# A change to a kernel

A Trainium2 kernel in raw Bass. Each change is traced through the code before it is run; then its result is given, and at the end why.

## The inputs

From the reference program:

~~~python
kernel_name = 'mk_prb_d1_jaxref_r4_24a59b'
_drawn_inputs = setup_inputs
def setup_inputs(seed: int=0):
    np.random.seed(seed)
    _w = jnp.asarray
    def _L0_attn_setup():
        import jax, jax.numpy as jnp
        import numpy as np
        H = 16
        key = jax.random.key(seed)
        ks = jax.random.split(key, 7)
        B, L, D, d = (1, 256, 256, 256 // H)
        s = 0.02
        return {'x': jax.random.normal(ks[0], (B, L, D), jnp.float32), 'Wq': jax.random.normal(ks[1], (D, D), jnp.float32) * s, 'Wk': jax.random.normal(ks[2], (D, D), jnp.float32) * s, 'Wv': jax.random.normal(ks[3], (D, D), jnp.float32) * s, 'Wo': jax.random.normal(ks[4], (D, D), jnp.float32) * s, 'gw': jax.random.normal(ks[5], (1, d), jnp.float32) * s, 'sw': jax.random.normal(ks[6], (1, d), jnp.float32) * s}
    _L0_attn_in = _L0_attn_setup()
    def _L0_ffn_setup():
        import jax, jax.numpy as jnp
        import numpy as np
        def _bitlinear(x, w_latent):
            scale = jax.lax.stop_gradient(jnp.clip(jnp.mean(jnp.abs(w_latent), axis=1, keepdims=True), 1e-05, None))
            tern = jnp.clip(jnp.round(w_latent / scale), -1.0, 1.0)
            w = w_latent + jax.lax.stop_gradient(tern - w_latent)
            return x @ (w * scale).T
        key = jax.random.key(seed)
        ks = jax.random.split(key, 6)
        dim, hidden, rank = (256, 1024, 16)
        B, S = (4, 1024)
        x = jax.random.normal(ks[0], (B, S, dim), dtype=jnp.float32)
        w_fc = 0.02 * jax.random.normal(ks[1], (hidden, dim), dtype=jnp.float32)
        w_proj = 0.02 * jax.random.normal(ks[2], (dim, hidden), dtype=jnp.float32)
        u = 0.02 * jax.random.normal(ks[3], (hidden, rank), dtype=jnp.float32)
        v = 0.02 * jax.random.normal(ks[4], (rank, dim), dtype=jnp.float32)
        fast_b = jax.random.normal(ks[5], (rank, rank), dtype=jnp.float32)
        gate = jnp.float32(0.05)
        return {'x': x, 'fast_b': fast_b, 'w_fc': w_fc, 'w_proj': w_proj, 'u': u, 'v': v, 'gate': gate}
    _L0_ffn_in = _L0_ffn_setup()
    _d = {'L0_attn_x': _L0_attn_in['x'], 'L0_attn_Wq': _L0_attn_in['Wq'], 'L0_attn_Wk': _L0_attn_in['Wk'], 'L0_attn_Wv': _L0_attn_in['Wv'], 'L0_attn_Wo': _L0_attn_in['Wo'], 'L0_attn_gw': _L0_attn_in['gw'], 'L0_attn_sw': _L0_attn_in['sw'], 'L0_ffn_fast_b': _L0_ffn_in['fast_b'], 'L0_ffn_w_fc': _L0_ffn_in['w_fc'], 'L0_ffn_w_proj': _L0_ffn_in['w_proj'], 'L0_ffn_u': _L0_ffn_in['u'], 'L0_ffn_v': _L0_ffn_in['v'], 'L0_ffn_gate': _L0_ffn_in['gate']}
    _x0 = _d['L0_attn_x']
    _d['L0_attn_x'] = jax.random.normal(jax.random.fold_in(jax.random.key(seed), 1), (8, 1024, 256), dtype=_x0.dtype)
    del _x0
    return _d
def setup_inputs(seed=0):
    import zlib
    import numpy as np
    out = dict(_drawn_inputs(seed))
    spreads = {}
    factors = {'L0_attn_Wq': 4.262,
     'L0_attn_Wk': 4.38,
     'L0_attn_Wv': 4.216,
     'L0_attn_Wo': 4.226,
     'L0_attn_gw': 8.0,
     'L0_attn_sw': 4.544,
     'L0_ffn_fast_b': 8.0,
     'L0_ffn_u': 8.0,
     'L0_ffn_v': 8.0,
     'L0_ffn_w_fc': 8.0}
    for name, (base, spread) in spreads.items():
        noise = np.random.default_rng([zlib.crc32(name.encode()), seed]).standard_normal(out[name].shape)
        drawn = base * np.exp(spread * noise) if base else spread * noise
        out[name] = jnp.asarray(drawn.astype(out[name].dtype))
    for name, factor in factors.items():
        out[name] = (out[name] * factor).astype(out[name].dtype)
    return out
~~~

## The kernel

This version passes the check below. Parts that the changes do not touch are left out, as marked.

~~~python
from contextlib import ExitStack
import numpy as np
import concourse.bass as bass
from concourse import mybir
F32 = mybir.dt.float32
F32R = mybir.dt.float32r
F16 = mybir.dt.float16
I32 = mybir.dt.int32
ALU = mybir.AluOpType
ACT = mybir.ActivationFunctionType
AX = mybir.AxisListType
P = 128
B, L, D = 8, 1024, 256
H, HD = 16, 16
HID = 1024
RANK = 16
KT = D // P
HT = HID // P
UNIT = 256
CH = UNIT // P
NU = L // UNIT
PAIRS = H // 2
LOGITS = D + RANK
# ... lines 24 to 32 stand in the diff
    return b + (u + k) // NU, (u + k) % NU
def exists(b):
    return not isinstance(b, int) or 0 <= b < B
def upto(b, u, per_unit, k):
    return (b * NU + u) * per_unit + k + 1
def started(value):
    return not isinstance(value, int) or value > 0
def gated_attention_ternary_ffn(nc, x, w_qk, w_qkvz_t, wo_t, gates, low_rank, w_fc, w_proj, shapes, out):
    x_v = x.rearrange("b l d -> (b l) d").rearrange("(t c p) d -> t p c d", c=CH, p=P)
    out_v = out.rearrange("b l d -> (b l) d").rearrange("(t c p) d -> t p c d", c=CH, p=P)
    with ExitStack() as ctx:
# ... lines 44 to 47 left out
        def sem(name):
            return ctx.enter_context(nc.semaphore(name))
# ... lines 50 to 55 left out
        ones = sb("ones", [P, P])
# ... lines 57 to 82 left out
        x_sb = sb("x_sb", [P, NU, CH, D])
        stats = sb("stats", [P, CH, 6])
        moments = sb("moments", [P, 2, CH, 2])
        neg_mean = sb("neg_mean", [P, 2, CH])
# ... lines 87 to 90 left out
        rstd = sb("rstd", [P, 2, CH])
        xn = sb("xn", [P, 2, CH, D])
        xt_h = sb("xt_h", [P, NU, CH, KT, P], F32R)
        z3 = sb("z3", [P, CH, P])
        z_stack = sb("z_stack", [P, NU, CH * P], F32R)
        xt_l = sb("xt_l", [P, NU, CH, KT, P], F32R)
        k_tok = sb("k_tok", [P, 2, CH, D])
        vg = sb("vg", [P, 2, CH, VG])
        q16 = sb("q16", [P, 2, KT, UNIT], F16)
        k16 = sb("k16", [P, 2, KT, UNIT], F16)
        k_stack = sb("k_stack", [P, 2, PAIRS, UNIT], F16)
        q_diag = sb("q_diag", [P, 2, PAIRS, 2, UNIT], F16)
        q_t = sb("q_t", [P, 2, KT, UNIT])
# ... lines 104 to 107 left out
        before = sb("before", [P, 2, CH, H])
# ... lines 109 to 112 left out
        write = sb("write", [P, 2, CH, H])
        decay_out = sb("decay_out", [P, CH, H])
        decay_rep = sb("decay_rep", [P, CH, D])
        decay_t = sb("decay_t", [P, 2, CH, KT, P])
# ... lines 117 to 119 left out
        state_diag = sb("state_diag", [P, KT, P])
# ... lines 121 to 137 left out
        front_a = psum("front_a")
        front_b = psum("front_b")
# ... lines 140 to 144 left out
        z_h_done = sem("z_h_done")
        z_l_done = sem("z_l_done")
        x_loaded = [sem(f"x_loaded{i}") for i in range(NU)]
# ... lines 148 to 152 left out
        zeroed = sem("zeroed")
# ... lines 154 to 157 left out
        wtok_h_done = sem("wtok_h_done")
# ... lines 159 to 172 stand in the diff
        k_tok_done = sem("k_tok_done")
# ... lines 174 to 184 left out
        log_c_done = sem("log_c_done")
        decay_done = sem("decay_done")
        write_step = sem("write_step")
        write_done = sem("write_done")
        decay_out_done = sem("decay_out_done")
        decay_rep_done = sem("decay_rep_done")
        decay_t_done = sem("decay_t_done")
        v_pad_done = sem("v_pad_done")
# ... lines 193 to 195 left out
        attn_full = sem("attn_full")
        attn_done = sem("attn_done")
        state_done = sem("state_done")
        state_diag_done = sem("state_diag_done")
# ... lines 200 to 203 left out
        sq_done = sem("sq_done")
# ... lines 205 to 223 left out
        def heads_bc(ap, n):
            return ap.unsqueeze(len(ap.shape)).to_broadcast([*ap.shape, n])
        def v_heads(par, c, first, count):
            flat = v_pad[:, par, c].rearrange("p h x -> p (h x)")[:, first * 2 * HD:(first + count) * 2 * HD]
            return flat.rearrange("p (g s e) -> p g s e", s=4, e=HD)[:, :, 0:4:3, :]
        block = ctx.enter_context(nc.Block())
        @block.sync
        def _(sp):
# ... lines 232 to 237 left out
            def store(b, u):
                if not exists(b):
                    return
                sp.wait_ge(y_out_done, upto(b, u, 1, 0))
                sp.dma_start(out_v[b * NU + u], y_out[:, u % 2]).then_inc(stored[u % 2], 16)
            def stack_queries(b, u):
# ... lines 244 to 252 left out
                for s in range(2):
                    for n, part in enumerate((0, 1, 0, 1)):
                        rows = slice(64 * s + HD * n, 64 * s + HD * (n + 1))
                        sp.dma_start(q_diag[rows, par, :, s, :],
                                     q16[64 * s:64 * s + 64, part]).then_inc(q_stacked[par], 16)
            def stack_keys(b, u):
# ... lines 259 to 265 left out
                for s in range(2):
                    for n, part in enumerate((0, 0, 1, 1)):
                        rows = slice(64 * s + HD * n, 64 * s + HD * (n + 1))
# ... lines 269 to 279 stand in the diff
                lanes = shapes[:, 2 * P:3 * P].rearrange("(g s e) n -> s e g n", g=4, s=2)[s]
                sp.dma_start(state_mask[64 * s:64 * s + 64, :], lanes).then_inc(heads_loaded, 16)
            sp.dma_start(w_stage[:, :, 0:2 * D + LOGITS],
# ... lines 283 to 294 left out
            for u in range(NU):
                slot(B - 1, u)
            slot(B, 0)
            for par in range(2):
# ... lines 299 to 355 stand in the diff
                if exists(pb):
                    pool.wait_ge(y_full, upto(pb, pu, 1, 0))
# ... lines 358 to 368 stand in the diff
                pool.wait_ge(y_scaled_done, upto(b, u, 1, 0))
                pb, pu = unit_after(b, u, -2)
                if exists(pb):
                    pool.wait_ge(stored[u % 2], (pb * (NU // 2) + pu // 2 + 1) * 16)
                nc.gpsimd.tensor_tensor(y_out[:, u % 2], y_scaled[:, u % 2], x_sb[:, u],
# ... lines 374 to 388 stand in the diff
                last.then_inc(below_done, 1)
# ... lines 390 to 397 stand in the diff
            below(fc_nat, HT, fc_scale, fc_below)
            pool.wait_ge(setup_v, V_PJ_SCALES)
            below(pj_nat, KT, pj_scale, pj_below)
            pool.wait_ge(zeroed, 5)
# ... lines 402 to 404 left out
            with pool.Fori(1, B - 1) as b:
                for u in range(NU):
                    slot(b, u)
            for u in range(NU):
                slot(B - 1, u)
# ... lines 410 to 418 stand in the diff
                par = u % 2
# ... lines 420 to 422 left out
                nc.scalar.activation(guess[:, par], log_var[:, par], ACT.Exp, scale=-0.5).then_inc(guess_done, 1)
# ... lines 424 to 475 stand in the diff
                act.wait_ge(vg_done, upto(b, u, CH, CH - 1))
                pb, pu = unit_after(b, u, -1)
# ... lines 478 to 481 left out
            def gate_log(b, u):
                if not exists(b):
                    return
# ... lines 485 to 498 stand in the diff
                act.wait_ge(log_c_done, upto(b, u, 1, 0))
                pb, pu = unit_after(b, u, -1)
                if exists(pb):
                    act.wait_ge(decay_out_done, upto(pb, pu, 1, 0))
                nc.scalar.activation(decay[:], log_c[:], ACT.Exp, scale=-1.0).then_inc(decay_done, 1)
# ... lines 504 to 521 stand in the diff
                for i in range(2):
                    half = slice(i * UNIT, (i + 1) * UNIT)
                    last = nc.scalar.activation(sq[:, n, half], relu[:, n, half], ACT.Square,
                                                scale=fc_scale[:, 0, 2 * q + i:2 * q + i + 1])
# ... lines 526 to 547 stand in the diff
                last.then_inc(abs_sums_done, 1)
            def token_weights_high():
                for t in range(KT):
# ... lines 551 to 553 left out
                    nc.scalar.activation(wtok_h[:, t, 2 * D:], w_stage[:, t, 2 * D:],
                                         ACT.Copy).then_inc(wtok_h_done, 1)
            def fc_taken(i):
                act.wait_ge(ffn_fill, FC_FILL[i] + 1)
                nc.scalar.activation(wfc_t[:, i // 2, 512 * (i % 2):512 * (i % 2) + 512], fc_banks[i][:],
                                     ACT.Copy).then_inc(ffn_taken, 1)
            def rank_high(i):
                act.wait_ge(ffn_fill, RANK_FILL[i] + 1)
                nc.scalar.activation(rank_w[:, 512 * i:512 * i + 512], score_bank[i][:],
                                     ACT.Copy).then_inc(ffn_taken, 1)
            def proj_taken(i):
                act.wait_ge(ffn_fill, PROJ_FILL[i] + 1)
                nc.scalar.activation(wproj_t[:, 2 * i:2 * i + 2, :],
                                     proj_banks[i][:].rearrange("p (t n) -> p t n", t=2),
                                     ACT.Copy).then_inc(ffn_taken, 1)
            def set_up():
                first, second = (0, 0), (0, 1)
# ... lines 571 to 574 left out
                act.wait_ge(abs_sums_done, 1)
# ... lines 576 to 582 stand in the diff
                values_gates(*first, 1)
                gate_exp(*first)
                gate_log(*first)
# ... lines 586 to 613 left out
        def _(dve):
# ... lines 615 to 681 left out
            def set_up():
                first, second = (0, 0), (0, 1)
# ... lines 684 to 720 left out
                waits_for_stats(*second)
                moments_of(*second)
# ... lines 723 to 729 stand in the diff
# ... lines 730 to 737 left out
            def stats_of(b, u):
# ... lines 739 to 741 left out
                for c in range(CH):
                    last = nc.vector.bn_stats(stats[:, c], x_sb[:, u, c])
                last.then_inc(stats_done, 1)
            def waits_for_stats(b, u):
# ... lines 746 to 751 stand in the diff
                for c in range(CH):
                    last = nc.vector.bn_aggr(moments[:, u % 2, c], stats[:, c])
                last.then_inc(moments_done, 1)
            def scalars_of(b, u):
                if not exists(b):
                    return
                par = u % 2
                pb, pu = unit_after(b, u, -2)
                if exists(pb):
                    dve.wait_ge(xn_done, upto(pb, pu, CH, CH - 1))
                dve.wait_ge(moments_done, upto(b, u, 1, 0))
                nc.vector.tensor_scalar(neg_mean[:, par], moments[:, par, :, 0], -1.0, None, ALU.mult)
                nc.vector.tensor_scalar(var_eps[:, par], moments[:, par, :, 1], EPS, None,
                                        ALU.add).then_inc(ln_ready, 1)
            def refine_rstd(b, u):
# ... lines 767 to 780 left out
            def xt_low(b, u):
                if not exists(b):
                    return
                dve.wait_ge(xt_h_done, upto(b, u, 1, 0))
                nc.vector.tensor_tensor(xt_l[:, u], front_a[:].rearrange("p (c t n) -> p c t n", c=CH, t=KT),
                                        xt_h[:, u].bitcast(F32), ALU.subtract).then_inc(xt_l_done, 1)
# ... lines 787 to 793 left out
            def keys_low(b, u):
                if not exists(b):
                    return
                dve.wait_ge(k16_h_done, upto(b, u, 1, 0))
                nc.vector.tensor_tensor(k16[:, 1], front_a[:].rearrange("p (t n) -> p t n", t=KT), k16[:, 0],
                                        ALU.subtract).then_inc(k16_l_done, 1)
            def dens(b, u):
# ... lines 801 to 808 left out
                nc.vector.tensor_scalar(write_den[:], exp_neg[:, :, H:2 * H], 1.0, None,
                                        ALU.add).then_inc(dens_done, 1)
            def sums_before(b, u):
# ... lines 812 to 817 left out
                nc.vector.tensor_tensor(before[:, par, 1], before[:, par, 0], log_den[:, 0],
                                        ALU.add).then_inc(before_step, 1)
# ... lines 820 to 822 left out
                else:
                    nc.vector.tensor_tensor(before[:, 1 - par, 0], before[:, par, 1], log_den[:, 1],
                                            ALU.add).then_inc(before_step, 1)
# ... lines 826 to 832 stand in the diff
                nc.vector.tensor_scalar(log_c[:], front_a[:, 0:CH * H].rearrange("p (c h) -> p c h", c=CH), 30.0, -30.0,
                                        ALU.min, ALU.max).then_inc(log_c_done, 1)
            def z_low(b, u):
                if not exists(b):
                    return
# ... lines 838 to 844 stand in the diff
                dve.wait_ge(decay_done, upto(b, u, 1, 0))
                nc.vector.scalar_tensor_tensor(out=write_full[:], in0=decay[:], scalar=1e-6, in1=write_den[:],
                                               op0=ALU.add, op1=ALU.mult).then_inc(write_step, 1)
                dve.wait_ge(write_step, upto(b, u, 2, 0))
                nc.vector.reciprocal(write_rec[:], write_full[:]).then_inc(write_step, 1)
                pb, pu = unit_after(b, u, -2)
                if exists(pb):
                    dve.wait_ge(v_pad_done, upto(pb, pu, CH, CH - 1))
# ... lines 853 to 858 stand in the diff
                nc.vector.scalar_tensor_tensor(out=decay_out[:], in0=decay[:], scalar=1e-6,
                                               in1=unscale[:].unsqueeze(1).to_broadcast([P, CH, H]),
                                               op0=ALU.add, op1=ALU.mult).then_inc(decay_out_done, 1)
            def mask(b, u, c, g):
                if not exists(b):
                    return
                dve.wait_ge(score_full, upto(b, u, 4 * CH, 4 * c + g))
                if started(upto(b, u, CH, c) - CH):
                    dve.wait_ge(values_done, upto(b, u, CH, c) - CH)
# ... lines 868 to 877 stand in the diff
                    dve.wait_ge(state_diag_done, upto(b, u, CH, c) - 1)
                if (u, c) == (0, 0):
                    nc.vector.tensor_copy(state[:], update).then_inc(state_done, 1)
                else:
# ... lines 882 to 894 stand in the diff
                dve.wait_ge(sq_done, upto(b, u, 4, q))
# ... lines 896 to 901 stand in the diff
            def scale_y(b, u):
                if not exists(b):
                    return
                dve.wait_ge(y_full, upto(b, u, 1, 0))
                pb, pu = unit_after(b, u, -2)
                if exists(pb):
                    dve.wait_ge(y_out_done, upto(pb, pu, 1, 0))
                nc.vector.tensor_tensor(y_scaled[:, u % 2], y_bank[:].rearrange("p (c n) -> p c n", c=CH),
                                        proj_scale[:].unsqueeze(1).to_broadcast([P, CH, D]),
                                        ALU.mult).then_inc(y_scaled_done, 1)
            def slot(b, u):
# ... lines 913 to 946 stand in the diff
            with dve.Fori(1, B - 1) as b:
                for u in range(NU):
# ... lines 949 to 953 left out
        def _(pe):
# ... lines 955 to 998 left out
            def set_up():
                first, second = (0, 0), (0, 1)
# ... lines 1001 to 1025 left out
            def tokens_t(b, u):
# ... lines 1027 to 1029 left out
                if exists(pb):
                    pe.wait_ge(log_c_done, upto(pb, pu, 1, 0))
                    pe.wait_ge(z_l_done, upto(pb, pu, 1, 0))
                for c in range(CH):
                    pe.wait_ge(xn_done, upto(b, u, CH, c))
# ... lines 1035 to 1041 stand in the diff
                    for lhs, rhs in ((xt_h, wtok_h), (xt_h, wtok_l), (xt_l, wtok_h)):
                        last = mm(place, lhs[:, u, c, t], rhs[:, t, cols:cols + width],
                                  start=(first and n == 0), stop=(final and n == 3 * KT - 1), skip_group_check=True)
                        n += 1
                return last
            def queries_t(b, u):
# ... lines 1048 to 1053 left out
                for o in range(KT):
                    n = 0
                    for t in range(KT):
                        for w, xs in ((wtok_h, xt_h), (wtok_l, xt_h), (wtok_h, xt_l)):
# ... lines 1058 to 1071 stand in the diff
                if c == 0:
# ... lines 1073 to 1079 stand in the diff
                pe.wait_ge(k_tok_done, upto(b, u, 1, 0))
                for t in range(KT):
# ... lines 1082 to 1088 stand in the diff
                pe.wait_ge(k16_l_done, upto(b, u, 1, 0))
                pe.wait_ge(before_step, upto(b, u, 2, 0))
                cum = front_a[:, 0:CH * H]
                mm(cum, causal_sb, log_den[:].rearrange("p c h -> p (c h)"), start=True, stop=False)
                mm(cum, ones[:], before[:, u % 2].rearrange("p c h -> p (c h)"), start=False, stop=True)
# ... lines 1094 to 1100 stand in the diff
                pe.wait_ge(vg_done, upto(b, u, CH, 1))
                pe.wait_ge(decay_rep_done, upto(b, u, 1, 0))
                for c in range(CH):
# ... lines 1104 to 1110 stand in the diff
                par = u % 2
# ... lines 1112 to 1121 left out
            def state_update(b, u, c):
                if not exists(b):
                    return
                par = u % 2
                pe.wait_ge(v_pad_done, upto(b, u, CH, c))
                if started(upto(b, u, CH, c) - 1):
                    pe.wait_ge(attn_done, upto(b, u, CH, c) - 1)
                for t in range(KT):
                    mm(attn_bank[:, (2 + t) * P:(3 + t) * P], k_tok[:, par, c, t * P:t * P + P],
                       v_heads(par, c, t * H // KT, H // KT), start=(t == 0), stop=False, skip_group_check=True)
# ... lines 1132 to 1156 left out
            def hidden(b, u, q):
                if not exists(b):
                    return
                bank = hid_bank[q % 2]
# ... lines 1161 to 1172 left out
            def projected(b, u, q):
# ... lines 1174 to 1187 left out
            def attn_projected(b, u):
# ... lines 1189 to 1194 left out
                for c in range(CH):
                    for t in range(KT):
                        for lhs, rhs in ((attn_h, wo_h), (attn_h, wo_l), (attn_l, wo_h)):
                            last = mm(y_bank[:, c * D:(c + 1) * D], lhs[:, par, c, t], rhs[:, t],
                                      start=False, stop=True, skip_group_check=True)
# ... lines 1200 to 1236 stand in the diff
                    pe.wait_ge(setup_v, V_PROJ_SCALE)
# ... lines 1238 to 1280 left out
~~~

## The check

Each version is built for the chip and then run in the instruction-level simulator with its race detector on. The run must end, and the outputs must be finite and agree with the reference within bounds. A version can fail by a data race, a semaphore race, a deadlock, NaN or inf, wrong values, a read of memory that it has not written, or a refusal by the build. The simulator fills memory that was never written with NaN and refuses most reads of bytes that still belong to an earlier tile.

## Change 1, to the kernel above

~~~diff
--- before.py
+++ after.py
@@ -24,9 +24,6 @@
 VG = LOGITS + 2 * H
 WTOK = 2 * D + VG
 EPS = 1e-5
-(XT, QT, KP, VG0, KT_, VG1, CUM, GCT) = range(8)
-FILLS = 8
-FRONT_A = (XT, KP, KT_, CUM)
 PART = 4
 STACK_DMAS = 2 * PART
 def unit_after(b, u, k):
@@ -159,14 +156,22 @@
         ffn_fill = sem("ffn_fill")
         ffn_taken = sem("ffn_taken")
         stats_done = sem("stats_done")
+        stats_seen = sem("stats_seen")
         moments_done = sem("moments_done")
         ln_ready = sem("ln_ready")
         log_var_done = sem("log_var_done")
         guess_done = sem("guess_done")
         newton_step = sem("newton_step")
         rstd_done = sem("rstd_done")
+        xn_begun = sem("xn_begun")
         xn_done = sem("xn_done")
-        front_full = sem("front_full")
+        xt_full = sem("xt_full")
+        q_full = sem("q_full")
+        k_full = sem("k_full")
+        vg_full = sem("vg_full")
+        kt_full = sem("kt_full")
+        cum_full = sem("cum_full")
+        decay_full = sem("decay_full")
         xt_h_done = sem("xt_h_done")
         xt_l_done = sem("xt_l_done")
         vg_done = sem("vg_done")
@@ -269,11 +274,11 @@
                         sp.dma_start(k_stack[rows, par],
                                      k16[64 * s:64 * s + 64, part]).then_inc(k_stacked[par], 16)
             def slot(b, u):
-                nxt = unit_after(b, u, 1)
+                nxt, prev = unit_after(b, u, 1), unit_after(b, u, -1)
                 stack_queries(*nxt)
                 stack_keys(*nxt)
                 load(*unit_after(b, u, 3))
-                store(*unit_after(b, u, -1))
+                store(*prev)
             load(0, 0)
             sp.dma_start(shapes_sb[:], shapes).then_inc(heads_loaded, 16)
             for s in range(2):
@@ -299,57 +304,63 @@
                 sp.wait_ge(stored[par], 16 * B * NU // 2)
         @block.gpsimd
         def _(pool):
-            def waits_to_normalise(b, u):
+            def normalise(b, u, c):
                 if not exists(b):
                     return
                 pool.wait_ge(rstd_done, upto(b, u, 1, 0))
-                if started(upto(b, u, FILLS, XT) - 2 * FILLS):
-                    pool.wait_ge(front_full, upto(b, u, FILLS, XT) - 2 * FILLS)
-            def normalise(b, u):
-                if not exists(b):
-                    return
-                for c in range(CH):
-                    nc.gpsimd.tensor_scalar(xn[:, u % 2, c], x_sb[:, u, c], neg_mean[:, u % 2, c:c + 1],
-                                            rstd[:, u % 2, c:c + 1], ALU.add, ALU.mult).then_inc(xn_done, 1)
+                pb, pu = unit_after(b, u, -2)
+                if exists(pb):
+                    pool.wait_ge(xt_full, upto(pb, pu, 1, 0))
+                pool.sem_inc(xn_begun, 1)
+                nc.gpsimd.tensor_scalar(xn[:, u % 2, c], x_sb[:, u, c], neg_mean[:, u % 2, c:c + 1],
+                                        rstd[:, u % 2, c:c + 1], ALU.add, ALU.mult).then_inc(xn_done, 1)
             def repeat_z(b, u):
                 if not exists(b):
                     return
                 pool.wait_ge(vg_done, upto(b, u, CH, CH - 1))
-                if started(upto(b, u, FILLS, CUM) - FILLS):
-                    pool.wait_ge(front_full, upto(b, u, FILLS, CUM) - FILLS)
+                pb, pu = unit_after(b, u, -1)
+                if exists(pb):
+                    pool.wait_ge(cum_full, upto(pb, pu, 1, 0))
                 nc.gpsimd.tensor_tensor(z3[:, :, 0:3 * RANK].rearrange("p c (s k) -> p c s k", s=3),
                                         vg[:, u % 2, :, D:LOGITS].unsqueeze(2).to_broadcast([P, CH, 3, RANK]),
                                         ones[:, 0:CH * 3 * RANK].rearrange("p (c s k) -> p c s k", c=CH, s=3),
                                         ALU.mult).then_inc(z3_done, 1)
-            def values_and_decay(b, u):
+            def weigh_values(b, u, c):
                 if not exists(b):
                     return
                 par = u % 2
                 pool.wait_ge(write_done, upto(b, u, 1, 0))
-                pool.wait_ge(vg_done, upto(b, u, CH, CH - 1))
+                pool.wait_ge(vg_done, upto(b, u, CH, c))
                 pb, pu = unit_after(b, u, -2)
                 if exists(pb):
                     pool.wait_ge(attn_full, upto(pb, pu, CH, CH - 1))
-                for c in range(CH):
-                    if c == CH - 1:
-                        pool.wait_ge(decay_out_done, upto(b, u, 1, 0))
-                        if started(upto(b, u, FILLS, GCT) - FILLS):
-                            pool.wait_ge(front_full, upto(b, u, FILLS, GCT) - FILLS)
-                    val = vg[:, par, c, 0:D].rearrange("p (g s e) -> p g s e", s=2, e=HD)
-                    fac = heads_bc(write[:, par, c], HD).rearrange("p (g s) e -> p g s e", s=2)
-                    nc.gpsimd.tensor_tensor(v_heads(par, c, 0, H), val, fac, ALU.mult).then_inc(v_pad_done, 1)
-                nc.gpsimd.tensor_scalar(decay_rep[:].rearrange("p c (h e) -> p (c h) e", e=HD),
-                                        heads_bc(decay_out[:].rearrange("p c h -> p (c h)"), HD), 1.0, 1.0,
-                                        ALU.mult, ALU.mult).then_inc(decay_rep_done, 1)
+                val = vg[:, par, c, 0:D].rearrange("p (g s e) -> p g s e", s=2, e=HD)
+                fac = heads_bc(write[:, par, c], HD).rearrange("p (g s) e -> p g s e", s=2)
+                nc.gpsimd.tensor_tensor(v_heads(par, c, 0, H), val, fac, ALU.mult).then_inc(v_pad_done, 1)
+            def repeat_decay(b, u):
+                if not exists(b):
+                    return
+                pool.wait_ge(decay_out_done, upto(b, u, 1, 0))
+                pb, pu = unit_after(b, u, -1)
+                if exists(pb):
+                    pool.wait_ge(decay_full, upto(pb, pu, 1, 0))
+                nc.gpsimd.tensor_tensor(decay_rep[:].rearrange("p c (h e) -> p (c h) e", e=HD),
+                                        heads_bc(decay_out[:].rearrange("p c h -> p (c h)"), HD),
+                                        ones[:, 0:HD].unsqueeze(1).to_broadcast([P, CH * H, HD]),
+                                        ALU.mult).then_inc(decay_rep_done, 1)
             def diagonal_state(b, u, c):
                 if not exists(b):
                     return
+                if (u, c) == (NU - 1, CH - 1):
+                    pool.wait_ge(zeroed, 3)
                 pool.wait_ge(state_done, upto(b, u, CH, c))
-                if (u, c) != (NU - 1, CH - 1):
+                if (u, c) == (NU - 1, CH - 1):
+                    nc.gpsimd.memset(state_diag[:], 0.0).then_inc(state_diag_done, 1)
+                else:
                     nc.gpsimd.tensor_tensor(state_diag[:], state[:],
                                             state_mask[:].unsqueeze(1).to_broadcast([P, KT, P]),
                                             ALU.mult).then_inc(state_diag_done, 1)
-            def attn_parts(b, u, c):
+            def attn_high(b, u, c):
                 if not exists(b):
                     return
                 pb, pu = unit_after(b, u, -2)
@@ -358,11 +369,12 @@
                 pool.wait_ge(attn_done, upto(b, u, CH, c))
                 nc.gpsimd.tensor_tensor(attn_h[:, u % 2, c], attn[:, c], ones[:].unsqueeze(1).to_broadcast([P, KT, P]),
                                         ALU.mult).then_inc(attn_h_done, 1)
+            def attn_low(b, u, c):
+                if not exists(b):
+                    return
                 pool.wait_ge(attn_h_done, upto(b, u, CH, c))
                 nc.gpsimd.tensor_tensor(attn_l[:, u % 2, c], attn[:, c], attn_h[:, u % 2, c].bitcast(F32),
                                         ALU.subtract).then_inc(attn_l_done, 1)
-                if (u, c) == (NU - 1, CH - 1):
-                    nc.gpsimd.memset(state_diag[:], 0.0).then_inc(state_diag_done, 1)
             def residual(b, u):
                 if not exists(b):
                     return
@@ -374,15 +386,19 @@
                                         ALU.add).then_inc(y_out_done, 1)
             def slot(b, u):
                 nxt, prev, after = unit_after(b, u, 1), unit_after(b, u, -1), unit_after(b, u, 2)
+                attn_high(b, u, 0)
                 repeat_z(*nxt)
+                normalise(*after, 0)
                 diagonal_state(b, u, 0)
-                attn_parts(b, u, 0)
-                waits_to_normalise(*after)
-                values_and_decay(*nxt)
-                normalise(*after)
+                normalise(*after, 1)
+                repeat_decay(*nxt)
+                attn_high(b, u, 1)
+                residual(*prev)
+                attn_low(b, u, 0)
+                weigh_values(*nxt, 0)
                 diagonal_state(b, u, 1)
-                attn_parts(b, u, 1)
-                residual(*prev)
+                weigh_values(*nxt, 1)
+                attn_low(b, u, 1)
             def below(nat, tiles, scales, low):
                 for t in range(tiles):
                     last = nc.gpsimd.tensor_scalar(low[:, t], nat[:, t], scales[:, 2, t:t + 1], None, ALU.is_lt)
@@ -390,8 +406,8 @@
             nc.gpsimd.memset(state_diag[:], 0.0).then_inc(zeroed, 1)
             nc.gpsimd.memset(ones[:], 1.0).then_inc(zeroed, 1)
             nc.gpsimd.memset(z3[:], 0.0).then_inc(zeroed, 1)
-            waits_to_normalise(0, 0)
-            normalise(0, 0)
+            normalise(0, 0, 0)
+            normalise(0, 0, 1)
             nc.gpsimd.memset(v_pad[:], 0.0).then_inc(zeroed, 1)
             nc.gpsimd.memset(q_diag[:], 0.0).then_inc(zeroed, 1)
             pool.wait_ge(setup_v, V_FC_SCALES)
@@ -410,9 +426,6 @@
             slot(B, 0)
         @block.scalar
         def _(act):
-            def filled(b, u, fill):
-                act.wait_ge(front_full, upto(b, u, FILLS, fill))
-                return front_a if fill in FRONT_A else front_b
             def rstd_guess(b, u):
                 if not exists(b):
                     return
@@ -424,52 +437,56 @@
             def xt_high(b, u):
                 if not exists(b):
                     return
-                bank = filled(b, u, XT)
+                act.wait_ge(xt_full, upto(b, u, 1, 0))
                 pb, pu = unit_after(b, u, -NU)
                 if exists(pb):
                     act.wait_ge(hid_full, upto(pb, pu, 4, 3))
-                nc.scalar.activation(xt_h[:, u], bank[:].rearrange("p (c t n) -> p c t n", c=CH, t=KT),
+                nc.scalar.activation(xt_h[:, u], front_a[:].rearrange("p (c t n) -> p c t n", c=CH, t=KT),
                                      ACT.Copy).then_inc(xt_h_done, 1)
-            def query_t(b, u):
-                if not exists(b):
-                    return
-                bank = filled(b, u, QT)
+            def queries_high(b, u):
+                if not exists(b):
+                    return
+                act.wait_ge(q_full, upto(b, u, 1, 0))
                 pb, pu = unit_after(b, u, -1)
                 if exists(pb):
                     act.wait_ge(q_stacked[1 - u % 2], stacked_upto(pb, pu))
-                nc.scalar.activation(q16[:, 0], bank[:].rearrange("p (t n) -> p t n", t=KT),
+                nc.scalar.activation(q16[:, 0], front_b[:].rearrange("p (t n) -> p t n", t=KT),
                                      ACT.Copy).then_inc(q16_h_done, 1)
+            def queries_full(b, u):
+                if not exists(b):
+                    return
+                act.wait_ge(q_full, upto(b, u, 1, 0))
                 pb, pu = unit_after(b, u, -2)
                 if exists(pb):
                     act.wait_ge(attn_full, upto(pb, pu, CH, CH - 1))
-                nc.scalar.activation(q_t[:, u % 2], bank[:].rearrange("p (t n) -> p t n", t=KT),
+                nc.scalar.activation(q_t[:, u % 2], front_b[:].rearrange("p (t n) -> p t n", t=KT),
                                      ACT.Copy).then_inc(q_t_done, 1)
             def keys(b, u):
                 if not exists(b):
                     return
-                bank = filled(b, u, KP)
+                act.wait_ge(k_full, upto(b, u, 1, 0))
                 pb, pu = unit_after(b, u, -2)
                 if exists(pb):
                     act.wait_ge(attn_full, upto(pb, pu, CH, CH - 1))
-                nc.scalar.activation(k_tok[:, u % 2], bank[:].rearrange("p (c n) -> p c n", c=CH),
+                nc.scalar.activation(k_tok[:, u % 2], front_a[:].rearrange("p (c n) -> p c n", c=CH),
                                      ACT.Copy).then_inc(k_tok_done, 1)
             def keys_high(b, u):
                 if not exists(b):
                     return
-                bank = filled(b, u, KT_)
+                act.wait_ge(kt_full, upto(b, u, 1, 0))
                 pb, pu = unit_after(b, u, -1)
                 if exists(pb):
                     act.wait_ge(k_stacked[1 - u % 2], stacked_upto(pb, pu))
-                nc.scalar.activation(k16[:, 0], bank[:].rearrange("p (t n) -> p t n", t=KT),
+                nc.scalar.activation(k16[:, 0], front_a[:].rearrange("p (t n) -> p t n", t=KT),
                                      ACT.Copy).then_inc(k16_h_done, 1)
             def values_gates(b, u, c):
                 if not exists(b):
                     return
-                bank = filled(b, u, [VG0, VG1][c])
+                act.wait_ge(vg_full, upto(b, u, CH, c))
                 pb, pu = unit_after(b, u, -2)
                 if exists(pb):
                     act.wait_ge(v_pad_done, upto(pb, pu, CH, CH - 1))
-                nc.scalar.activation(vg[:, u % 2, c], bank[:, 0:VG], ACT.Copy).then_inc(vg_done, 1)
+                nc.scalar.activation(vg[:, u % 2, c], front_b[:, 0:VG], ACT.Copy).then_inc(vg_done, 1)
             def gate_exp(b, u):
                 if not exists(b):
                     return
@@ -485,14 +502,15 @@
                 act.wait_ge(dens_done, upto(b, u, 2, 1))
                 pb, pu = unit_after(b, u, -1)
                 if exists(pb):
-                    act.wait_ge(front_full, upto(pb, pu, FILLS, CUM))
+                    act.wait_ge(cum_full, upto(pb, pu, 1, 0))
                     act.wait_ge(before_step, upto(pb, pu, 2, 1))
                 nc.scalar.activation(log_den[:], gate_den[:], ACT.Ln).then_inc(log_den_done, 1)
             def z_high(b, u):
                 if not exists(b):
                     return
-                bank = filled(b, u, CUM)
-                nc.scalar.activation(z_stack[:, u], bank[:, CH * H:CH * H + CH * P], ACT.Copy).then_inc(z_h_done, 1)
+                act.wait_ge(cum_full, upto(b, u, 1, 0))
+                act.wait_ge(log_c_done, upto(b, u, 1, 0))
+                nc.scalar.activation(z_stack[:, u], front_a[:, CH * H:CH * H + CH * P], ACT.Copy).then_inc(z_h_done, 1)
             def decay_exp(b, u):
                 if not exists(b):
                     return
@@ -504,18 +522,24 @@
             def decay_transposed(b, u):
                 if not exists(b):
                     return
-                bank = filled(b, u, GCT)
+                act.wait_ge(decay_full, upto(b, u, 1, 0))
                 pb, pu = unit_after(b, u, -2)
                 if exists(pb):
                     act.wait_ge(attn_done, upto(pb, pu, CH, CH - 1))
-                nc.scalar.activation(decay_t[:, u % 2], bank[:].rearrange("p (c t n) -> p c t n", c=CH, t=KT),
+                nc.scalar.activation(decay_t[:, u % 2], front_b[:].rearrange("p (c t n) -> p c t n", c=CH, t=KT),
                                      ACT.Copy).then_inc(decay_t_done, 1)
-            def squares(b, u, q):
+            def rectified(b, u, q):
                 if not exists(b):
                     return
                 n = q % 2
                 act.wait_ge(hid_full, upto(b, u, 4, q))
+                if started(upto(b, u, 4, q) - 2):
+                    act.wait_ge(sq_done, upto(b, u, 4, q) - 2)
                 nc.scalar.activation(relu[:, n], hid_bank[n][:], ACT.Relu).then_inc(relu_done, 1)
+            def squares(b, u, q):
+                if not exists(b):
+                    return
+                n = q % 2
                 if started(upto(b, u, 4, q) - 2):
                     act.wait_ge(sq_l_done, upto(b, u, 4, q) - 2)
                 act.wait_ge(relu_done, upto(b, u, 4, q))
@@ -526,22 +550,27 @@
                 last.then_inc(sq_done, 1)
             def slot(b, u):
                 nxt, prev, after = unit_after(b, u, 1), unit_after(b, u, -1), unit_after(b, u, 2)
-                query_t(*nxt)
+                rectified(*prev, 0)
+                squares(*prev, 0)
+                queries_high(*nxt)
+                queries_full(*nxt)
+                rectified(*prev, 1)
+                squares(*prev, 1)
+                rectified(*prev, 2)
+                squares(*prev, 2)
                 keys(*nxt)
-                squares(*prev, 0)
                 values_gates(*nxt, 0)
-                squares(*prev, 1)
                 keys_high(*nxt)
+                rectified(*prev, 3)
+                squares(*prev, 3)
                 values_gates(*nxt, 1)
                 gate_exp(*nxt)
                 gate_log(*nxt)
-                squares(*prev, 2)
                 rstd_guess(*after)
                 decay_exp(*nxt)
                 z_high(*nxt)
-                squares(*prev, 3)
+                xt_high(*after)
                 decay_transposed(*nxt)
-                xt_high(*after)
             def abs_sums(nat, tiles, scales, scratch):
                 for t in range(tiles):
                     last = nc.scalar.activation(scratch[:, t], nat[:, t], ACT.Abs, accum_out=scales[:, 0, t:t + 1])
@@ -576,7 +605,8 @@
                 abs_sums(pj_nat, KT, pj_scale, pj_below)
                 xt_high(*first)
                 token_weights_high()
-                query_t(*first)
+                queries_high(*first)
+                queries_full(*first)
                 keys(*first)
                 values_gates(*first, 0)
                 keys_high(*first)
@@ -723,7 +753,8 @@
                 scalars_of(*second)
                 clip_log(*first)
                 refine_rstd(*second)
-                decays(*first)
+                write_factors(*first)
+                decay_output(*first)
                 z_low(*first)
                 dve.wait_ge(below_done, 2)
                 ternary(pj_nat, KT, pj_scale, pj_below)
@@ -746,6 +777,7 @@
                 if not exists(b):
                     return
                 dve.wait_ge(stats_done, upto(b, u, 1, 0))
+                dve.sem_inc(stats_seen, 1)
             def moments_of(b, u):
                 if not exists(b):
                     return
@@ -826,7 +858,7 @@
             def clip_log(b, u):
                 if not exists(b):
                     return
-                dve.wait_ge(front_full, upto(b, u, FILLS, CUM))
+                dve.wait_ge(cum_full, upto(b, u, 1, 0))
                 pb, pu = unit_after(b, u, -1)
                 if exists(pb):
                     dve.wait_ge(decay_done, upto(pb, pu, 1, 0))
@@ -838,7 +870,7 @@
                 dve.wait_ge(z_h_done, upto(b, u, 1, 0))
                 nc.vector.tensor_tensor(z_stack[0:RANK, u], front_a[0:RANK, CH * H:CH * H + CH * P],
                                         z_stack[0:RANK, u].bitcast(F32), ALU.subtract).then_inc(z_l_done, 1)
-            def decays(b, u):
+            def write_factors(b, u):
                 if not exists(b):
                     return
                 par = u % 2
@@ -853,6 +885,10 @@
                 dve.wait_ge(write_step, upto(b, u, 2, 1))
                 nc.vector.tensor_tensor(write[:, par], write_rec[:], vg[:, par, :, LOGITS + H:VG],
                                         ALU.mult).then_inc(write_done, 1)
+            def decay_output(b, u):
+                if not exists(b):
+                    return
+                dve.wait_ge(decay_done, upto(b, u, 1, 0))
                 pb, pu = unit_after(b, u, -1)
                 if exists(pb):
                     dve.wait_ge(decay_rep_done, upto(pb, pu, 1, 0))
@@ -868,10 +904,9 @@
                 nc.vector.tensor_tensor(masked[:, c, g].rearrange("p (h n) -> p h n", h=4),
                                         score_bank[g % 2][:].rearrange("p (h n) -> p h n", h=4),
                                         causal_sb.unsqueeze(1).to_broadcast([P, 4, P]), ALU.mult).then_inc(mask_done, 1)
-            def chunk_out(b, u, c):
-                if not exists(b):
-                    return
-                par = u % 2
+            def carry_state(b, u, c):
+                if not exists(b):
+                    return
                 dve.wait_ge(attn_full, upto(b, u, CH, c))
                 update = attn_bank[:, 2 * P:4 * P].rearrange("p (t n) -> p t n", t=KT)
                 if started(upto(b, u, CH, c) - 1):
@@ -882,13 +917,18 @@
                     if started(upto(b, u, CH, c) - 1):
                         dve.wait_ge(state_done, upto(b, u, CH, c) - 1)
                     nc.vector.tensor_tensor(state[:], state[:], update, ALU.add).then_inc(state_done, 1)
+            def chunk_out(b, u, c):
+                if not exists(b):
+                    return
+                par = u % 2
+                dve.wait_ge(attn_full, upto(b, u, CH, c))
                 dve.wait_ge(decay_t_done, upto(b, u, 1, 0))
                 pb, pu = unit_after(b, u, -1)
                 if exists(pb):
                     dve.wait_ge(attn_l_done, upto(pb, pu, CH, c))
                 nc.vector.tensor_tensor(attn[:, c], attn_bank[:, 0:2 * P].rearrange("p (t n) -> p t n", t=KT),
                                         decay_t[:, par, c], ALU.mult).then_inc(attn_done, 1)
-            def split_squares(b, u, q):
+            def squares_high(b, u, q):
                 if not exists(b):
                     return
                 n = q % 2
@@ -896,6 +936,10 @@
                 if started(upto(b, u, 4, q) - 4):
                     dve.wait_ge(proj_done, upto(b, u, 4, q) - 4)
                 nc.vector.tensor_copy(sq_h[:, q], sq[:, n]).then_inc(sq_h_done, 1)
+            def squares_low(b, u, q):
+                if not exists(b):
+                    return
+                n = q % 2
                 dve.wait_ge(sq_h_done, upto(b, u, 4, q))
                 nc.vector.tensor_tensor(sq_l[:, q], sq[:, n], sq_h[:, q].bitcast(F32),
                                         ALU.subtract).then_inc(sq_l_done, 1)
@@ -913,34 +957,41 @@
                 nxt, prev, after = unit_after(b, u, 1), unit_after(b, u, -1), unit_after(b, u, 2)
                 mask(b, u, 0, 0)
                 mask(b, u, 0, 1)
+                squares_high(*prev, 0)
+                mask(b, u, 0, 2)
                 queries_low(*nxt)
-                mask(b, u, 0, 2)
                 mask(b, u, 0, 3)
+                squares_low(*prev, 0)
+                squares_high(*prev, 1)
+                mask(b, u, 1, 0)
                 stats_of(*after)
-                split_squares(*prev, 0)
+                squares_high(*prev, 2)
+                waits_for_stats(*after)
+                moments_of(*after)
+                squares_low(*prev, 1)
+                squares_low(*prev, 2)
+                carry_state(b, u, 0)
                 keys_low(*nxt)
                 chunk_out(b, u, 0)
+                scalars_of(*after)
+                squares_high(*prev, 3)
                 dens(*nxt)
-                waits_for_stats(*after)
-                mask(b, u, 1, 0)
-                moments_of(*after)
+                squares_low(*prev, 3)
+                refine_rstd(*after)
+                sums_before(*nxt)
                 mask(b, u, 1, 1)
-                scalars_of(*after)
-                sums_before(*nxt)
-                split_squares(*prev, 1)
                 mask(b, u, 1, 2)
+                clip_log(*nxt)
                 mask(b, u, 1, 3)
-                clip_log(*nxt)
-                refine_rstd(*after)
-                decays(*nxt)
+                decay_output(*nxt)
                 z_low(*nxt)
-                split_squares(*prev, 2)
-                split_squares(*prev, 3)
+                scale_y(*prev)
+                write_factors(*nxt)
+                xt_low(*after)
+                carry_state(b, u, 1)
+                chunk_out(b, u, 1)
                 if isinstance(b, int) and (b, u) == (0, 0):
                     output_weights()
-                chunk_out(b, u, 1)
-                xt_low(*after)
-                scale_y(*prev)
             set_up()
             for u in range(NU):
                 slot(0, u)
@@ -1035,7 +1086,7 @@
                     for t in range(KT):
                         at = (c * KT + t) * P
                         last = nc.tensor.transpose(front_a[:, at:at + P], xn[:, u % 2, c, t * P:t * P + P], ident_sb)
-                last.then_inc(front_full, 1)
+                last.then_inc(xt_full, 1)
             def token_product(place, u, c, cols, width, first, final):
                 n = 0
                 for t in range(KT):
@@ -1058,14 +1109,14 @@
                             last = mm(front_b[:, o * UNIT:(o + 1) * UNIT], w[:, t, o * P:o * P + P], xs[:, u, :, t],
                                       start=(o == n == 0), stop=(n == 3 * KT - 1), skip_group_check=True)
                             n += 1
-                last.then_inc(front_full, 1)
+                last.then_inc(q_full, 1)
             def keys(b, u):
                 if not exists(b):
                     return
                 pe.wait_ge(xt_l_done, upto(b, u, 1, 0))
                 for c in range(CH):
                     last = token_product(front_a[:, c * D:(c + 1) * D], u, c, D, D, c == 0, True)
-                last.then_inc(front_full, 1)
+                last.then_inc(k_full, 1)
             def values_gates(b, u, c):
                 if not exists(b):
                     return
@@ -1073,7 +1124,7 @@
                     pe.wait_ge(q16_l_done, upto(b, u, 1, 0))
                 else:
                     pe.wait_ge(vg_done, upto(b, u, CH, 0))
-                token_product(front_b[:, 0:VG], u, c, 2 * D, VG, True, True).then_inc(front_full, 1)
+                token_product(front_b[:, 0:VG], u, c, 2 * D, VG, True, True).then_inc(vg_full, 1)
             def keys_t(b, u):
                 if not exists(b):
                     return
@@ -1082,7 +1133,7 @@
                     for c in range(CH):
                         at = t * UNIT + c * P
                         last = nc.tensor.transpose(front_a[:, at:at + P], k_tok[:, u % 2, c, t * P:t * P + P], ident_sb)
-                last.then_inc(front_full, 1)
+                last.then_inc(kt_full, 1)
             def cumulate(b, u):
                 if not exists(b):
                     return
@@ -1094,7 +1145,7 @@
                 pe.wait_ge(z3_done, upto(b, u, 1, 0))
                 for c in range(CH):
                     last = nc.tensor.transpose(front_a[:, CH * H + c * P:CH * H + c * P + P], z3[:, c], ident_sb)
-                last.then_inc(front_full, 1)
+                last.then_inc(cum_full, 1)
             def decay_rows(b, u):
                 if not exists(b):
                     return
@@ -1104,7 +1155,7 @@
                     for t in range(KT):
                         at = (c * KT + t) * P
                         last = nc.tensor.transpose(front_b[:, at:at + P], decay_rep[:, c, t * P:t * P + P], ident_sb)
-                last.then_inc(front_full, 1)
+                last.then_inc(decay_full, 1)
             def scores(b, u, c, g):
                 if not exists(b):
                     return
@@ -1200,37 +1251,37 @@
                 last.then_inc(y_full, 1)
             def slot(b, u):
                 nxt, prev, after = unit_after(b, u, 1), unit_after(b, u, -1), unit_after(b, u, 2)
+                hidden(*prev, 0)
                 scores(b, u, 0, 0)
                 scores(b, u, 0, 1)
                 queries_t(*nxt)
                 scores(b, u, 0, 2)
+                hidden(*prev, 1)
+                scores(b, u, 0, 3)
+                hidden(*prev, 2)
+                scores(b, u, 1, 0)
                 keys(*nxt)
-                scores(b, u, 0, 3)
-                hidden(*prev, 0)
+                hidden(*prev, 3)
                 values_gates(*nxt, 0)
                 keys_t(*nxt)
                 state_update(b, u, 0)
                 values(b, u, 0)
-                hidden(*prev, 1)
                 carried(b, u, 0)
                 values_gates(*nxt, 1)
-                scores(b, u, 1, 0)
                 scores(b, u, 1, 1)
+                scores(b, u, 1, 2)
                 projected(*prev, 0)
-                hidden(*prev, 2)
-                scores(b, u, 1, 2)
+                projected(*prev, 1)
+                projected(*prev, 2)
+                projected(*prev, 3)
+                state_update(b, u, 1)
+                cumulate(*nxt)
                 scores(b, u, 1, 3)
-                projected(*prev, 1)
-                cumulate(*nxt)
-                hidden(*prev, 3)
-                state_update(b, u, 1)
+                attn_projected(*prev)
                 values(b, u, 1)
+                tokens_t(*after)
+                decay_rows(*nxt)
                 carried(b, u, 1)
-                projected(*prev, 2)
-                decay_rows(*nxt)
-                projected(*prev, 3)
-                tokens_t(*after)
-                attn_projected(*prev)
             set_up()
             for u in range(NU):
                 if u == 1:
~~~

### Trace

1. Hunks in order.
- Fill constants `FILLS`, `FRONT_A` removed.
- `front_full` becomes `xt_full`, `q_full`, `k_full`, `vg_full`, `kt_full`, `cum_full`, `decay_full`; `stats_seen`, `xn_begun` added.
- Sync: `store(*prev)`, same value.
- Pool: `normalise` per chunk (`xn`); `values_and_decay` split into `weigh_values` (`v_pad`) and `repeat_decay` (`decay_rep`, now tensor_tensor with `ones`); `attn_parts` split; the `state_diag` memset moves into `diagonal_state`; slot reordered.
- ACT: `query_t` and `squares` split; `z_high` gains a wait on `log_c_done`; `xt_high` goes before `decay_transposed`.
- DVE: `decays`, `chunk_out` and `split_squares` are split and reordered; `output_weights` goes last.
- PE: one semaphore per fill; slot reordered.

2. Do the counts match the increments? `xt_full`, `q_full`, `k_full`, `kt_full`, `cum_full` and `decay_full` rise once per unit, and waits use `upto(b, u, 1, 0)`: 1 for (0,0), 17 for (4,0), 32 for (7,3). `vg_full` rises twice per unit, and ACT waits `upto(b, u, CH, c)`: 1, 2, then up to 64. Each is incremented by PE alone, in program order. Eight extra semaphores net; the full count is in left-out lines, against 256 per core in the Trainium skill's overview. `stats_seen` and `xn_begun` have no printed waiter, so no wait can be met by a wrong increment of them.

3. `front_a` across a slot. PE order: `keys(nxt)`, `keys_t(nxt)`, `cumulate(nxt)`, `tokens_t(after)`. `keys` waits `xt_l_done`; `keys_t` waits `k_tok_done`; `cumulate` waits `k16_l_done`; `tokens_t` waits `log_c_done` and `z_l_done` of `nxt`. Does a DVE read meet an ACT read in the bank? The Trainium skill's PSUM page makes two engines' simultaneous reads of one bank and quadrant a collision. `clip_log` reads first, `z_high` now waits `log_c_done`, `z_low` waits `z_h_done`, and `xt_low` waits `xt_h_done`. Each reader follows the other.

4. `front_b`. `values_gates(nxt, 0)` waits `q16_l_done`, chunk 1 waits `vg_done`, and `decay_rows` waits `vg_done` for chunk 1. ACT's `queries_full` directly follows `queries_high`, while DVE's `queries_low` reads the bank. The lines holding its waits, and those of `queries_t`, are left out and unaltered; the two ACT copies have the same order and waits as inside `query_t`, so the split adds no new overlap.

5. Does `decay_output` before `write_factors` expose `decay`? ACT's `decay_exp` for unit n+1 waits only `log_c_done(n+1)` and `decay_out_done(n)`. The latter no longer implies that `write_factors(n)` has read `decay`. In slot terms, `write_factors(n)` sits near the end of one slot and `clip_log(n+1)` in the middle of the next. DVE itself executes `dve.wait_ge(write_step, upto(b, u, 2, 0))` after the reading instruction, hence that instruction has completed before `clip_log(n+1)` issues, and `log_c_done(n+1)` carries this to ACT. The write is ordered. The reader of `write_den` is behind the same wait before `dens(n+1)`.

6. `state_diag`. `diagonal_state(u, 0)` overwrites what `carried(u, 0)` read. It waits `state_done(u, 0)`; `carry_state` waits `attn_full(u, 0)`, which follows that chunk's PE work. In slot u, `carried(u, 1)` needs the product of `diagonal_state(u, 0)`, which Pool issues before anything depending on chunk 1. At (3, 1) the memset still gives one `state_diag_done`, now before `attn_low`. `zeroed` ≥ 3 is already met, since Pool waited for 5. Counts stay two per unit.

7. Pool for deadlock, middle trip slot(3, 1). `attn_high(…,0)` needs `chunk_out(…,0)`. `repeat_z(nxt)` needs `vg_done` for chunk 1; ACT gets that after `squares(prev, 3)`, whose `sq_l_done(1)` is given by DVE before `carry_state`. `normalise(after)` needs `refine_rstd(after)`; ACT's `rstd_guess` lies after `gate_log(nxt)`, and DVE's `dens(nxt)` precedes refine. `repeat_decay(nxt)` needs `decay_output(nxt)`, needing `cumulate(nxt)`, whose `z3_done` comes from the already passed `repeat_z`. `attn_high(…,1)` needs `carried(…,1)`, behind `tokens_t(after)` and `decay_rows(nxt)`; both `normalise` calls and `repeat_decay` are earlier in Pool. No cycle.

8. DVE against PE. `mask(1,3)` follows `clip_log`; PE issues `cumulate` then `scores(1,3)`. `cumulate` needs `sums_before(nxt)`, earlier than `mask(1,1)`. `projected(prev, 0..3)` precede `cumulate` and need squares up to 3; `squares_low(prev, 3)` precedes `sums_before`. `scale_y(prev)` needs `attn_projected(prev)`, before `values(1)`, while `attn_low(prev, 1)` ended Pool's former slot. `write_factors(nxt)` comes next and no earlier PE step of this slot needs it: `v_pad(nxt)` is first used in the following slot.

9. Squares with two `sq` slots: ACT's q = 2 waits `sq_l_done` of q = 0, issued by DVE before `squares_high(2)`. q = 3 waits that of q = 1, issued after `squares_high(2)` and before `squares_high(3)`. `squares_low(1)` reads `sq[:, 1]` untouched until then. `relu` reuse waits `sq_done` of q - 2. Closed.

10. Sync: `load` three units ahead reuses the prev `x_sb` slot; its waits are left out. If it waits for `residual(prev)`, `stats_of(after)` consumes the load made one sync slot earlier, which needs only the residual of unit u-2, done in Pool slot u-1. `stack_queries` and `stack_keys` precede that load in their slot.

11. Buffers with a moved writer. `xn` waits `xt_full` of u-2; `z3` waits `cum_full` of u-1; `decay_rep` waits `decay_full` of u-1; `decay_out` waits `decay_rep_done` of u-1. `vg` reuse waits for `v_pad_done` of both chunks. `attn[:, c]` waits `attn_l_done(prev, c)`, so splitting high from low is covered. `attn_bank` chunk 1 waits `attn_done` of chunk 0, with `carry_state(0)` earlier on the FIFO DVE queue.

12. New operands. `repeat_decay`: out [P, 32, 16], decay broadcast [P, 32, 16], `ones[:, 0:HD]` broadcast [P, 32, 16], all SBUF, F32, on GpSimd; `ones` is written before `zeroed` reaches 5. The value equals the former multiply by 1.

13. First and last trips. DVE set-up runs `write_factors(first)`, then `decay_output(first)`. Pool's set-up calls in 402 to 404 are left out; a direct use of a removed name there cannot be excluded or shown. `output_weights` at the end of slot (0,0) precedes `attn_projected(0,0)` in slot (0,1), and PE waits `V_PROJ_SCALE` at u = 1. In `slot(B, 0)` only prev work exists; every split function keeps its `exists` return.

14. Weighing: no fault follows from the printed lines. The riskiest new access is ACT's rewrite of `decay` after the reordered `write_factors`, closed by DVE's wait on `write_step` ahead of `log_c_done`. Residual doubt sits in the left-out set-up lines and in waits of `queries_low`. The forecast is a pass.

Verdict before the run: it passes the check (chance of passing: 88 in 100).

### Result

The version passed the check. It also gave the right result on a Trainium2 chip.

## Why change 1 passed

A near version failed with a data race:

~~~text
RaceCondition: Single-core race (core 0)
READ(xn) without proper synchronization with prior op WRITE(xn) which is Pool instruction #28, but this READ is only synchronized with Pool instructions through #25.
Prior Instruction I-470 :  PL TensorScalarPtr out=[dt.float32@xn_set+512:[[1024, 128], [1, 256]]] in=[dt.float32@x_sb_set+512:[[2048, 128], [1, 256]], dt.float32@neg_mean_set+2:[[4, 128], [1, 1]], dt.float32@rstd_set+2:[[4, 128], [1, 1]]] op0=AluOpType.add reverse0=False op1=AluOpType.mult reverse1=False apply_transpose=False is_tensor_scalar_addr=False is_scalar_tensor_tensor=False is_tensor_tensor_scan=False negate_second_output=False  update:S[xn_done]++1
[cut]
~~~

From that version to this one (the hunks that bear on the fault; 4 others are left out):

~~~diff
--- before.py
+++ after.py
@@ -387,16 +387,16 @@
             def slot(b, u):
                 nxt, prev, after = unit_after(b, u, 1), unit_after(b, u, -1), unit_after(b, u, 2)
+                attn_high(b, u, 0)
                 repeat_z(*nxt)
+                normalise(*after, 0)
                 diagonal_state(b, u, 0)
+                normalise(*after, 1)
                 repeat_decay(*nxt)
-                normalise(*after, 1)
-                attn_high(b, u, 0)
+                attn_high(b, u, 1)
                 residual(*prev)
+                attn_low(b, u, 0)
+                weigh_values(*nxt, 0)
+                diagonal_state(b, u, 1)
                 weigh_values(*nxt, 1)
-                attn_high(b, u, 1)
-                diagonal_state(b, u, 1)
-                weigh_values(*nxt, 0)
-                normalise(*after, 0)
-                attn_low(b, u, 0)
                 attn_low(b, u, 1)
             def below(nat, tiles, scales, low):
~~~

The weak point is one counter shared by both chunks of `xn`. PE takes chunk `c` after `pe.wait_ge(xn_done, upto(b, u, CH, c))`. That names a chunk only if Pool normalises chunk 0 before chunk 1. This rule comes from the code.

For unit (0, 1) the waits are 3 and 4. Here the Pool slot has `normalise(*after, 0)`, then `diagonal_state(b, u, 0)`, then `normalise(*after, 1)`, so count 3 means chunk 0 has landed.

The near version had `normalise(*after, 1)` early and `normalise(*after, 0)` after both `weigh_values` calls. Chunk 1 then raised the count to 3, and PE could read chunk 0 unwritten. The message agrees: the write goes to `xn_set+512` with `neg_mean_set+2`, which is parity 1, chunk 0, and is Pool #28, while the read is ordered only through #25. The reader is not named; it is likely the chunk 0 transpose in `tokens_t`. #25 is likely chunk 1's normalise, with the two `weigh_values` between.

The same reversal of `weigh_values` would break `pe.wait_ge(v_pad_done, upto(b, u, CH, c))`. The run stopped before showing that, so it is not run; this version restores that order too.

The trace in hindsight. The forecast was right. No step alone decided it; the verdict rests on the counts of step 2 and the order checks of steps 5, 7, 8 and 11. The gap is that step 11 tests only the reuse of `xn` ("waits `xt_full` of u-2") and step 2 only the fill counters. Neither sets Pool's chunk order against PE's `xn_done` threshold, the point where the near version broke. Step 4 rests on left-out waits of `queries_low` and `queries_t`, step 10 on left-out waits of `load`, and step 13 on left-out Pool set-up calls. The pass settles these for the checker, and the chip run gave the right result.

To carry over. When a change splits a per-chunk loop and reorders the calls, check that each producer still issues its chunks in the order that the consumer's thresholds on the shared counter assume.
